# Deeper prefetch of expert input rows, per-bank finish of the combine accumulation, and retimed row collection in the MoE stage

A Trainium2 kernel in raw Bass, reviewed for correctness before it was run.

## The reference

~~~python
import numpy as np
import jax
import jax.numpy as jnp
def _softmax(x, axis=-1):
    return jax.nn.softmax(x, axis=axis)
def _gelu(x):
    return jax.nn.gelu(x, approximate=True)
def _silu(x):
    return jax.nn.silu(x)
def _sigmoid(x):
    return jax.nn.sigmoid(x)
def _layernorm(x, axis=-1, eps=1e-05):
    m = jnp.mean(x, axis=axis, keepdims=True)
    v = jnp.var(x, axis=axis, keepdims=True)
    return (x - m) / jnp.sqrt(v + eps)
def _scatter_add(tgt, idx, src, axis=0):
    return tgt.at[idx].add(src)
def _segment_sum(src, seg, n):
    return jax.ops.segment_sum(src, seg, n)
kernel_name = 'mk_xattn_ffn_d1_seqx_r8_f8f17d'
def setup_inputs(seed: int=0):
    np.random.seed(seed)
    _w = jnp.asarray
    def _rec_inputs():
        import jax
        import jax.numpy as jnp
        _rk = jax.random.key(seed)
        x = -0.0002928 + 1 * jax.random.normal(jax.random.fold_in(_rk, 1), (2, 256, 256), jnp.float32)
        _lenS = 256 - jax.random.randint(jax.random.fold_in(_rk, 7), (2,), 0, max(1, 256 // 4) + 1, jnp.int32)
        _lenS2 = 512 - jax.random.randint(jax.random.fold_in(_rk, 8), (2,), 0, max(1, 512 // 4) + 1, jnp.int32)
        _ctx_512P = jax.random.normal(jax.random.fold_in(_rk, 11), (2, 16, 64), jnp.float32)
        _ctx_512c = jax.random.dirichlet(jax.random.fold_in(_rk, 511), 0.3 * jnp.ones((16,), jnp.float32), (2, 512))
        _ctx_512t = jnp.einsum('bsk,bkd->bsd', _ctx_512c, _ctx_512P)
        _ctx_512t = _ctx_512t * jax.lax.rsqrt(jnp.mean(jnp.square(_ctx_512t)) + 1e-12) * 0.953939
        ctx_512 = 0.000227908 + 0.99994 * (_ctx_512t + 0.3 * jax.random.normal(jax.random.fold_in(_rk, 611), (2, 512, 64), jnp.float32))
        return (x, ctx_512)
    x, ctx_512 = _rec_inputs()
    def _L0_xattn_setup():
        import jax, jax.numpy as jnp
        import numpy as np
        B, S, L = (2, 128, 128)
        DIM_Q, H, K, D_C, D_CQ, R = (256, 16, 128, 64, 192, 64)
        def _rope_tables(length, dim):
            inv = 1.0 / 10000.0 ** (jnp.arange(0, dim, 2, dtype=jnp.float32) / dim)
            f = jnp.arange(length, dtype=jnp.float32)[:, None] * inv[None, :]
            sin = jnp.repeat(jnp.sin(f), 2, axis=-1)
            cos = jnp.repeat(jnp.cos(f), 2, axis=-1)
            return (sin, cos)
        def _rotate_half(x):
            half = x.shape[-1] // 2
            return jnp.concatenate([-x[..., half:], x[..., :half]], axis=-1)
        def _apply_rope(x, sin, cos):
            return x * cos + _rotate_half(x) * sin
        key = jax.random.key(seed)
        ks = jax.random.split(key, 8)
        return {'hidden_q': jax.random.normal(ks[0], (B, S, DIM_Q), jnp.float32), 'kv_c': jax.random.normal(ks[1], (B, L, D_C), jnp.float32), 'Wq': jax.random.normal(ks[2], (H * K, DIM_Q), jnp.float32) / np.sqrt(DIM_Q).astype(np.float32), 'w_kc_q': jax.random.normal(ks[3], (H, K, D_CQ), jnp.float32) / np.sqrt(K).astype(np.float32), 'w_kc_kv': jax.random.normal(ks[4], (H, K, D_C), jnp.float32) / np.sqrt(K).astype(np.float32), 'W_qr': jax.random.normal(ks[5], (H, D_CQ, R), jnp.float32) / np.float32(np.sqrt(D_CQ) * np.sqrt(R)), 'W_kr': jax.random.normal(ks[6], (H, D_C, R), jnp.float32) / np.sqrt(D_C).astype(np.float32), 'Wo': jax.random.normal(ks[7], (DIM_Q, H * K), jnp.float32) / np.sqrt(H * K).astype(np.float32)}
    _L0_xattn_all = _L0_xattn_setup()
    _L0_xattn_in = {k: v for k, v in _L0_xattn_all.items() if k in ('Wq', 'w_kc_q', 'w_kc_kv', 'W_qr', 'W_kr', 'Wo')}
    del _L0_xattn_all
    def _L0_ffn_setup():
        import jax, jax.numpy as jnp
        from jax import lax
        import numpy as np
        B, S, H = (1, 256, 256)
        E = 32
        G = 4
        TOPK_GROUP = 2
        TOP_K = 4
        SCALE = 2.5
        MOE_I = 128
        def _noaux_tc_gate(x_flat, gate_weight, bias):
            T = x_flat.shape[0]
            logits = x_flat.astype(jnp.float32) @ gate_weight.T
            scores = jax.nn.sigmoid(logits)
            scores_for_choice = scores + bias
            grp = scores_for_choice.reshape(T, G, E // G)
            group_scores = lax.top_k(grp, 2)[0].sum(-1)
            gidx = lax.top_k(group_scores, TOPK_GROUP)[1]
            gmask = jax.nn.one_hot(gidx, G, dtype=scores.dtype).sum(1)
            smask = jnp.repeat(gmask, E // G, axis=1)
            masked = jnp.where(smask > 0, scores_for_choice, 0.0)
            topk_idx = lax.top_k(masked, TOP_K)[1]
            tw = jnp.take_along_axis(scores, topk_idx, axis=1)
            tw = tw / (tw.sum(-1, keepdims=True) + 1e-20) * SCALE
            return (topk_idx, tw)
        def _swiglu(x, w_gate, w_up, w_down):
            return jax.nn.silu(x @ w_gate.T) * (x @ w_up.T) @ w_down.T
        key = jax.random.key(seed)
        ks = jax.random.split(key, 9)
        w_scale = 0.02
        return {'hidden_states': jax.random.normal(ks[0], (B, S, H), jnp.float32), 'gate_weight': jax.random.normal(ks[1], (E, H), jnp.float32) * w_scale, 'e_score_correction_bias': jnp.zeros((E,), jnp.float32), 'w1': jax.random.normal(ks[2], (E, MOE_I, H), jnp.float32) * w_scale, 'w3': jax.random.normal(ks[3], (E, MOE_I, H), jnp.float32) * w_scale, 'w2': jax.random.normal(ks[4], (E, H, MOE_I), jnp.float32) * w_scale, 'ws1': jax.random.normal(ks[5], (MOE_I, H), jnp.float32) * w_scale, 'ws3': jax.random.normal(ks[6], (MOE_I, H), jnp.float32) * w_scale, 'ws2': jax.random.normal(ks[7], (H, MOE_I), jnp.float32) * w_scale}
    _L0_ffn_all = _L0_ffn_setup()
    _L0_ffn_in = {k: v for k, v in _L0_ffn_all.items() if k in ('gate_weight', 'e_score_correction_bias', 'w1', 'w3', 'w2', 'ws1', 'ws3', 'ws2')}
    del _L0_ffn_all
    return {'x': x, 'ctx_512': ctx_512, 'L0_xattn_Wq': _L0_xattn_in['Wq'], 'L0_xattn_w_kc_q': _L0_xattn_in['w_kc_q'], 'L0_xattn_w_kc_kv': _L0_xattn_in['w_kc_kv'], 'L0_xattn_W_qr': _L0_xattn_in['W_qr'], 'L0_xattn_W_kr': _L0_xattn_in['W_kr'], 'L0_xattn_Wo': _L0_xattn_in['Wo'], 'L0_ffn_gate_weight': _L0_ffn_in['gate_weight'], 'L0_ffn_e_score_correction_bias': _L0_ffn_in['e_score_correction_bias'], 'L0_ffn_w1': _L0_ffn_in['w1'], 'L0_ffn_w3': _L0_ffn_in['w3'], 'L0_ffn_w2': _L0_ffn_in['w2'], 'L0_ffn_ws1': _L0_ffn_in['ws1'], 'L0_ffn_ws3': _L0_ffn_in['ws3'], 'L0_ffn_ws2': _L0_ffn_in['ws2']}
def reference(x, ctx_512, L0_xattn_Wq, L0_xattn_w_kc_q, L0_xattn_w_kc_kv, L0_xattn_W_qr, L0_xattn_W_kr, L0_xattn_Wo, L0_ffn_gate_weight, L0_ffn_e_score_correction_bias, L0_ffn_w1, L0_ffn_w3, L0_ffn_w2, L0_ffn_ws1, L0_ffn_ws3, L0_ffn_ws2):
    import jax
    import jax.numpy as jnp
    def _L0_xattn_ref(hidden_q, kv_c, Wq, w_kc_q, w_kc_kv, W_qr, W_kr, Wo):
        import jax, jax.numpy as jnp
        import numpy as np
        B, S, L = (2, 128, 128)
        DIM_Q, H, K, D_C, D_CQ, R = (256, 16, 128, 64, 192, 64)
        def _rope_tables(length, dim):
            inv = 1.0 / 10000.0 ** (jnp.arange(0, dim, 2, dtype=jnp.float32) / dim)
            f = jnp.arange(length, dtype=jnp.float32)[:, None] * inv[None, :]
            sin = jnp.repeat(jnp.sin(f), 2, axis=-1)
            cos = jnp.repeat(jnp.cos(f), 2, axis=-1)
            return (sin, cos)
        def _rotate_half(x):
            half = x.shape[-1] // 2
            return jnp.concatenate([-x[..., half:], x[..., :half]], axis=-1)
        def _apply_rope(x, sin, cos):
            return x * cos + _rotate_half(x) * sin
        Bv, Sv, _ = hidden_q.shape
        _, Lv, _ = kv_c.shape
        q_hk = (hidden_q @ Wq.T).reshape(Bv, Sv, H, K)
        q_big = jnp.einsum('bshk,hkq->bshq', q_hk, w_kc_q)
        sin_q, cos_q = _rope_tables(Sv, D_CQ)
        q_big = _apply_rope(q_big, sin_q[None, :, None, :], cos_q[None, :, None, :])
        sin_k, cos_k = _rope_tables(Lv, D_C)
        kv_r = _apply_rope(kv_c, sin_k[None], cos_k[None])
        q_r = jnp.einsum('bshq,hqr->bhsr', q_big, W_qr)
        k_r = jnp.einsum('bld,hdr->bhlr', kv_r, W_kr)
        scores = jnp.einsum('bhsr,bhlr->bhsl', q_r, k_r)
        attn = jax.nn.softmax(scores, axis=-1)
        ctx_c = jnp.einsum('bhsl,bld->bhsd', attn, kv_r)
        ctx_lat = jnp.einsum('bhsd,hkd->bhsk', ctx_c, w_kc_kv)
        ctx = ctx_lat.transpose(0, 2, 1, 3).reshape(Bv, Sv, H * K)
        return ctx @ Wo.T
    def _L0_ffn_ref(hidden_states, gate_weight, e_score_correction_bias, w1, w3, w2, ws1, ws3, ws2):
        import jax, jax.numpy as jnp
        from jax import lax
        import numpy as np
        B, S, H = (1, 256, 256)
        E = 32
        G = 4
        TOPK_GROUP = 2
        TOP_K = 4
        SCALE = 2.5
        MOE_I = 128
        def _noaux_tc_gate(x_flat, gate_weight, bias):
            T = x_flat.shape[0]
            logits = x_flat.astype(jnp.float32) @ gate_weight.T
            scores = jax.nn.sigmoid(logits)
            scores_for_choice = scores + bias
            grp = scores_for_choice.reshape(T, G, E // G)
            group_scores = lax.top_k(grp, 2)[0].sum(-1)
            gidx = lax.top_k(group_scores, TOPK_GROUP)[1]
            gmask = jax.nn.one_hot(gidx, G, dtype=scores.dtype).sum(1)
            smask = jnp.repeat(gmask, E // G, axis=1)
            masked = jnp.where(smask > 0, scores_for_choice, 0.0)
            topk_idx = lax.top_k(masked, TOP_K)[1]
            tw = jnp.take_along_axis(scores, topk_idx, axis=1)
            tw = tw / (tw.sum(-1, keepdims=True) + 1e-20) * SCALE
            return (topk_idx, tw)
        def _swiglu(x, w_gate, w_up, w_down):
            return jax.nn.silu(x @ w_gate.T) * (x @ w_up.T) @ w_down.T
        b, s, h = hidden_states.shape
        x = hidden_states.reshape(-1, h)
        T = x.shape[0]
        topk_idx, topk_w = _noaux_tc_gate(x, gate_weight, e_score_correction_bias)
        combine = jnp.zeros((T, E), x.dtype).at[jnp.arange(T)[:, None], topk_idx].add(topk_w)
        def body(acc, packed):
            w1e, w3e, w2e, ce = packed
            return (acc + ce[:, None] * _swiglu(x, w1e, w3e, w2e), None)
        routed, _ = lax.scan(body, jnp.zeros_like(x), (w1, w3, w2, combine.T))
        shared = _swiglu(x, ws1, ws3, ws2)
        return (routed + shared).reshape(b, s, h)
    x = x + _L0_xattn_ref(_layernorm(x, axis=-1), ctx_512, L0_xattn_Wq, L0_xattn_w_kc_q, L0_xattn_w_kc_kv, L0_xattn_W_qr, L0_xattn_W_kr, L0_xattn_Wo)
    x = x + _L0_ffn_ref(_layernorm(x, axis=-1), L0_ffn_gate_weight, L0_ffn_e_score_correction_bias, L0_ffn_w1, L0_ffn_w3, L0_ffn_w2, L0_ffn_ws1, L0_ffn_ws3, L0_ffn_ws2)
    return x
_drawn_inputs = setup_inputs
def setup_inputs(seed=0):
    import zlib
    import numpy as np
    out = dict(_drawn_inputs(seed))
    spreads = {'L0_ffn_e_score_correction_bias': (0.0, 0.539)}
    factors = {'L0_ffn_gate_weight': 4.904,
     'L0_ffn_w1': 3.979,
     'L0_ffn_w3': 3.903,
     'L0_ffn_w2': 3.916,
     'L0_ffn_ws1': 5.034,
     'L0_ffn_ws3': 4.941,
     'L0_ffn_ws2': 4.962}
    for name, (base, spread) in spreads.items():
        noise = np.random.default_rng([zlib.crc32(name.encode()), seed]).standard_normal(out[name].shape)
        drawn = base * np.exp(spread * noise) if base else spread * noise
        out[name] = jnp.asarray(drawn.astype(out[name].dtype))
    for name, factor in factors.items():
        out[name] = (out[name] * factor).astype(out[name].dtype)
    return out
~~~

## The kernel before

This version passed the check below.

Parts that the change does not touch are left out, as marked.

~~~python
from contextlib import ExitStack
import numpy as np
import concourse.bass as bass
from concourse import mybir
ALU = mybir.AluOpType
ACT = mybir.ActivationFunctionType
AX = mybir.AxisListType
F32 = mybir.dt.float32
F32R = mybir.dt.float32r
U32 = mybir.dt.uint32
P = 128
B, S, D = 2, 256, 256
L, DC = 512, 64
H, K, R, CQ = 16, 128, 64, 192
T = B * S
TT = T // P
ND = D // P
LC = L // P
HALF = CQ // 2
E, G, GE, TOPG, TOPK, I = 32, 4, 8, 2, 4, 128
SCALE = 2.5
EPS = 1e-5
HG = 4
NG = H // HG
NPG = HG // 2
NP = H // 2
NQT = 3
TAIL = 2 * HALF - P
REST = HALF - TAIL
WM = HG * (D + CQ)
WG = NPG * NQT * P + NPG * P
WN = HG * (DC + D)
WGRP = WM + WG + WN
TILES = H * B * (S // P)
TPG = TILES // NG
WE = 2 * ND * I + D
NX = E + 1
BLK = 64
NU = E
DIR = 12
NG_U = NU - DIR
XG, XS, YS, GS = 4, 4, 4, 4
NK = TT * TOPK
C_LT, C_ONE, C_IOTA, C_PAD, C_VAL, C_TS, C_TI, C_END = 0, P, P + E, P + E + BLK, P + 2 * E + BLK, P + 2 * E + BLK + NK, \
    P + 3 * E + BLK + NK, P + 4 * E + BLK + NK
C_OV, C_END = C_END, C_END + E
SPL_M = 3
GRPS = TILES // 4
QR, PR = 3, 4
LOOK, ALAG, CLAG = 2, 5, 7
PACE = 3
BY_V = (1, 3)
def build(nc, x, ctx_kv, w_attn, w_gate, gate_bias, w_exp, rope_q, rope_kv, ident_in, iota_in, w_sh, moe_c, iota_t, xn_dram, y_dram, out):
    with ExitStack() as stack:
        def sb(name, shape, dt=F32):
            return stack.enter_context(nc.sbuf_tensor(name, shape, dt))
        def sem(name):
            return stack.enter_context(nc.semaphore(name))
        x_sb = sb("x_sb", [P, TT, D])
        xn = sb("xn", [P, TT, D])
        xnT = sb("xnT", [P, 2, ND, T], F32R)
        nmat = sb("nmat", [P, NP, D])
        rope = sb("rope", [P, NQT, 2, S])
        rtmp = sb("rtmp", [P, 4, T])
        kdup = sb("kdup", [P, 2, B * L], F32R)
        prob = sb("prob", [P, 3, L])
        pT = sb("pT", [P, PR, LC, S])
        ctmp = sb("ctmp", [P, 2, S])
        ctT = sb("ctT", [P, NP, T])
# ... lines 70 to 104 left out
        found = sb("found", [P, E])
        idx = sb("idx", [P, 2, NU], U32)
        eo = sb("eo", [P, E], U32)
        place = sb("place", [P, 2, NK], U32)
# ... lines 109 to 117 left out
        def sb_early(name, shape, dt=F32):
            return early.enter_context(nc.sbuf_tensor(name, shape, dt))
# ... lines 120 to 127 left out
        bank = [stack.enter_context(nc.psum_tensor(f"bank{i}", [P, 512], F32)) for i in range(8)]
# ... lines 129 to 144 left out
        cnt_ps = bank[7][0:E, 0:E]
        inv_ps = bank[7][0:BLK, 0:2 * NU]
        xt_ps = bank[3]
        hu_ps = bank[0:2]
        gt_ps = bank[6]
        acc_ps = (bank[4], bank[7])
        sw_ps = bank[7][0:BLK, D:D + 2 * DIR]
        yu_ps = (bank[2], bank[5])
        def half_of(g):
# ... lines 154 to 169 left out
        def woT(g, i):
            a = half_of(g) + WM + WG + HG * DC + i * D
            return wring[:, a:a + D]
        m_v = msplit[:, 0:2 * ND * NPG * NQT * P].rearrange("p (s d j k n) -> p s d j k n", s=2, d=ND, j=NPG, k=NQT)
        moe = kvtab[:, :, :, :].rearrange("p n a c -> p (n a c)")
        rt_flat = rtmp[:, :, :].rearrange("p a t -> p (a t)")
        w_shared = rt_flat[:, 0:WE]
        xT_f = kvr[:, :, :, :].rearrange("p n a c -> p (n a c)").rearrange("p (d t) -> p d t", d=ND)
        xraw_T = pT[:, :, :, :].rearrange("p r c s -> p (r c s)")[:, 0:ND * T].rearrange("p (d t) -> p d t", d=ND)
        lgT = masked[:, :, :].rearrange("p t e -> p (t e)")
        eq_v = prob[:, 0, :]
        sh_s, sh_g = prob[:, 1, :], prob[:, 2, :]
        ct_flat = ctT[:, :, :].rearrange("p n t -> p (n t)")
        ones = xnT[:, :, :, :].rearrange("p a d t -> p (a d t)")
        one_ov, one_st = ones[:, 0:T], ones[:, T:2 * T]
        one_both = ones[:, 0:2 * T].rearrange("p (s i e) -> p s i e", s=2, e=E)
        one_r = ones[:, 2 * T:4 * T].rearrange("p (i r) -> p i r", r=BLK)
        sel_a, sel_b, em_a = ct_flat[:, 4 * T:5 * T], ct_flat[:, 5 * T:6 * T], ct_flat[:, 6 * T:6 * T + T // 2]
        xg = rope[:, :, :, :].rearrange("p k a s -> p (k a) s")
        xTu = nmat[:, 0:XS, :].rearrange("p r (d q) -> p r d q", d=ND)
        yu = nmat[:, XS:XS + YS, :]
        kv_flat = kv[:, :, :].rearrange("p n c -> p (n c)")
        su = kv_flat[:, 0:2 * I].rearrange("p (r n) -> p r n", r=2)
        gu = kv_flat[:, 2 * I:4 * I].rearrange("p (r n) -> p r n", r=2)
        gTu = ctmp[:, :, :].rearrange("p a s -> p (a s)")[:, 0:GS * P].rearrange("p (r n) -> p r n", r=GS)
        one_hot = kdup[:, :, :].rearrange("p a t -> p (a t)").rearrange("p (r i t) -> p r i t", r=2, i=2)
        yd = xnT[:, :, :, :].rearrange("p a d t -> p (a d t)").rearrange("p (r i a d) -> p r i a d", r=2, i=2, a=2)
        tokens = rt_flat[:, 2 * T:3 * T]
        w_both = ct_flat[:, 6 * T:6 * T + 2 * NK * DIR].rearrange("p (s i e) -> p s i e", s=2, e=DIR)
        w_ov, w_st = w_both[:, 0, :, :], w_both[:, 1, :, :]
        y4 = ctT[:, :, :].rearrange("p n t -> p (n t)").rearrange("p (t k d) -> p t k d", t=TT, k=TOPK)
        iota_over = moe[:, C_OV:C_END]
        lower, ones_e, iota_b = moe[:, C_LT:C_ONE], moe[:, C_ONE:C_IOTA], moe[:, C_IOTA:C_PAD]
        pad_row, val_row = moe[:, C_PAD:C_VAL], moe[:, C_VAL:C_TS]
        tri_s, tri_i = moe[0:E, C_TS:C_TI], moe[0:E, C_TI:C_OV]
        probs = [prob[:, 0, :], prob[:, 1, :], prob[:, 2, :], xn[:, 0:2, :].rearrange("p t d -> p (t d)")]
        wide = xn[:, 2:4, :].rearrange("p t (s m) -> p t s m", s=2)
# ... lines 207 to 213 left out
        d_sh = sem("d_sh"); d_moe = sem("d_moe"); d_xn = [sem(f"d_xn{i}") for i in range(TT)]
        d_xg = [sem(f"d_xg{i}") for i in range(XG)]; d_yu = [sem(f"d_yu{i}") for i in range(YS // 2)]
        d_y4 = [sem(f"d_y4{i}") for i in range(TT * TOPK)]
        d_out = sem("d_out")
# ... lines 218 to 226 left out
        s_mm = sem("s_mm"); s_max = sem("s_max"); s_exp = sem("s_exp"); s_inv = sem("s_inv")
        t_mm = sem("t_mm"); t_out = sem("t_out"); t_outv = sem("t_outv")
        r_mm = sem("r_mm"); s_wide = sem("s_wide"); pv_mm = sem("pv_mm"); c_half = sem("c_half"); c_sum = sem("c_sum")
        o_mm = sem("o_mm"); x1_done = sem("x1_done"); x1_stat = sem("x1_stat"); x2_std = sem("x2_std"); x2_mv = sem("x2_mv"); x2_n = sem("x2_n")
        y_mm = sem("y_mm"); y_fa = sem("y_fa"); n_mm = sem("n_mm"); n_ev = sem("n_ev"); rs_done = sem("rs_done"); lg_n = sem("lg_n")
        gs_mm = sem("gs_mm"); gate_c = sem("gate_c")
        lgT_mm = sem("lgT_mm"); lgT_ev = sem("lgT_ev"); lg_mm = sem("lg_mm"); lg_sc = sem("lg_sc")
        sh1_mm = sem("sh1_mm"); sh3_mm = sem("sh3_mm"); sh_silu = sem("sh_silu"); sh_gated = sem("sh_gated")
        sh_mm = sem("sh_mm"); sh_sum = sem("sh_sum")
        em_done = sem("em_done"); cnt_mm = sem("cnt_mm"); rank_mm = sem("rank_mm"); ov_done = sem("ov_done")
        base_mm = sem("base_mm"); cmp_done = sem("cmp_done"); eo_mm = sem("eo_mm"); eo_done = sem("eo_done")
        st_done = sem("st_done"); ov_one = sem("ov_one"); r_done = sem("r_done")
        inv_mm = sem("inv_mm"); idx_done = sem("idx_done")
        placed = sem("placed")
        xt_mm = sem("xt_mm"); xt_ev = sem("xt_ev"); hu_mm = sem("hu_mm"); su_done = sem("su_done"); gu_done = sem("gu_done")
        gt_mm = sem("gt_mm"); gt_ev = sem("gt_ev"); yu_mm = sem("yu_mm"); yu_ev = sem("yu_ev")
        fill_in = sem("fill_in"); q_own = sem("q_own"); q_swap = sem("q_swap")
        d_iota = sem("d_iota"); w_one = sem("w_one"); sw_mm = sem("sw_mm"); sw_done = sem("sw_done")
        oh_done = sem("oh_done"); yd_hi = sem("yd_hi"); acc_mm = sem("acc_mm")
        fin = sem("fin")
        PLAN = [
            {2: "M0", 3: "M1", 4: "-P0 -P1 -P2 A0", 5: "-N0 -N1", 6: "B0", 7: "C0 G0", 8: "M2 M3", 9: "A1 G1", 10: "B1 R0 R1 R2", 11: "C1", 13: "N0", 15: "P0 P1 P2"},
            {0: "-N1", 3: "M0 M1", 6: "A0 B0 M2", 7: "G0 M3 C0", 9: "z0 A1 B1", 10: "R0 R1 R2", 11: "C1", 12: "G1", 14: "P0 P1", 15: "P2 N0"},
            {1: "-N1", 2: "M0", 3: "M1", 6: "A0 B0", 7: "M2 C0", 8: "G0 M3", 10: "A1 B1", 11: "R0 R1 R2 C1", 13: "N0", 14: "G1", 15: "N1"},
            {0: "-P0 -P1 -P2", 2: "O0 O1 O2 O3", 8: "O4", 11: "S0", 15: "O5 O6"},
        ]
        def steps(t):
            g = t // TPG
            for s in PLAN[g].get(t % TPG, "").split():
                yield (g, s[1], int(s[2])) if s[0] == "-" else (g + 1, s[0], int(s[1]))
        PROLOGUE = [(0, s[0], int(s[1])) for s in "W6 M0 W2 X0 M1 W3 A0 B0 x0 G0 C0 M2 W5 z0 M3 R0 K0 R1 R2 A1 B1 C1 G1".split()]
        SEQ = PROLOGUE + [s for t in range(TILES) for s in steps(t)]
        USED = [s for s in SEQ if s[1] in "MGABCN" or (s[1] in "RP" and s[2] == NQT - 1)]
        USE = {s: u for u, s in enumerate(USED)}
        BY_DVE = [(NPG * g + i, "xyz".index(kind)) for g, kind, i in SEQ if kind in "xyz"]
        BY_POOL = [(p, k) for p in range(NP) for k in range(NQT) if (p, k) not in BY_DVE]
        TURNED = [s for s in USED if s[1] in "ABC"]
        def use(g, kind, i):
            return USE[g, kind, i]
        N_DONE = [max(use(g, kind, i) for kind, i in (("N", 1), ("M", HG - 1), ("G", 1))) + 1 for g in range(NG)]
        Q_DONE = [[max(use(g, kind, j) for kind in "ABC") + 1 for j in range(NPG)] for g in range(NG)]
        def await_out(eng, t):
            n, r = divmod(t, 4)
            k = len([i for i in range(r + 1) if i in BY_V])
            if r + 1 > k or n:
                eng.wait_ge(t_out, (4 - len(BY_V)) * n + r + 1 - k)
            if k or (n and BY_V):
                eng.wait_ge(t_outv, len(BY_V) * n + k)
        def m_parts(u, i):
            src = work[u % 2][:, 0:ND * CQ].rearrange("p (d a n) -> p d a n", d=ND, a=2)
# ... lines 277 to 282 left out
        def rope_tile(eng, link, g, j, k, scratch):
            if g >= 1:
                eng.wait_ge(wk_full, use(g - 1, "RP"[j], 2) + 1)
            own, other = abuf[:, j, k, :], abuf[:, j, NQT + k, :]
            cos = rope[:, k, 0, :].unsqueeze(1).to_broadcast([P, B, S])
            sin = rope[:, k, 1, :].unsqueeze(1).to_broadcast([P, B, S])
            t0, t1 = rtmp[:, scratch, :], rtmp[:, scratch + 1, :]
            eng.tensor_tensor(t0.rearrange("p (b s) -> p b s", b=B), own.rearrange("p (b s) -> p b s", b=B), cos, ALU.mult)
# ... lines 291 to 298 left out
        def await_ropes(eng):
            eng.wait_ge(rope_p, len(BY_POOL))
            if BY_DVE:
                eng.wait_ge(rope_a, len(BY_DVE))
        @block.sync
        def _(sp):
# ... lines 305 to 316 left out
            sp.dma_start(kvtab[:, :, :, :], rope_kv).then_inc(d_kv, 16)
            sp.dma_start(rope[:, :, :, :], rope_q).then_inc(d_rope, 16)
            load_group(0, "g")
            load_group(0, "n")
# ... lines 321 to 359 left out
            for j in range(NG_U // 2):
                sp.wait_ge(yu_ev, j + 1)
                r = 2 * j % YS
                sp.dma_start(y_dram[2 * j * P:(2 * j + 2) * P, :].rearrange("(r p) d -> p r d", r=2), yu[:, r:r + 2, :]) \
                  .then_inc(d_yu[j % (YS // 2)], 16)
            for tt in range(TT):
                sp.wait_ge(fin, tt + 1)
# ... lines 367 to 369 left out
        def _(pe):
# ... lines 371 to 388 left out
            def step(g, kind, i):
# ... lines 390 to 418 left out
                elif kind in "RP":
# ... lines 420 to 428 left out
                    else:
                        pe.matmul(work[u % 2][:, :], gmat[:, j, i, :], roped[:, j, i, :],
                                  start=False, stop=True, skip_group_check=True).then_inc(wk_full, 1)
                elif kind == "W":
                    fill(i)
# ... lines 434 to 446 left out
                elif kind == "O":
                    pe.wait_ge(wk_out, len(USED))
                    pe.wait_ge(q_lo, NP)
                    pe.wait_ge(c_sum, 2 * i + 2)
# ... lines 451 to 485 left out
            def attend(n):
# ... lines 487 to 490 left out
                for lc in range(LC):
                    for hh in range(2):
                        mm = pe.matmul(pv_ps[hh * DC:(hh + 1) * DC, 0:S], kvr[:, b * LC + lc, 0, :],
                                       pT[:, (2 * n + hh) % PR, lc, :], start=(lc == 0), stop=(lc == LC - 1))
                        if lc == LC - 1:
                            mm.then_inc(pv_mm, 1)
# ... lines 497 to 502 left out
            for t in range(TILES):
# ... lines 504 to 506 left out
                n, late = divmod(t - ALAG, 4)
                if late == 0 and n >= 0:
                    attend(n)
                if late == 1 and n >= 0:
                    quotients(n)
                for s in steps(t):
# ... lines 513 to 532 left out
            def keep_busy(n):
                for _ in range(n):
                    pe.matmul(bank[0][:, :], kdup[:, 0, 0:P], kdup[:, 0, 0:L], start=True, stop=True)
            def logits_T(k):
                for dc in range(ND):
                    for tt in range(2 * k, 2 * k + 2):
                        mm = pe.matmul(lgT_ps[tt * E:(tt + 1) * E, :], gateT[:, dc, :], xraw_T[:, dc, tt * P:(tt + 1) * P],
                                       start=(dc == 0), stop=(dc == ND - 1))
                mm.then_inc(lgT_mm, 1)
            def slot_weights():
                pe.wait_ge(w_one, 2)
                for k in range(NK):
                    mm = pe.matmul(sw_ps, f(one_r[:, k, :]), w_both[:, :, k, :], start=(k == 0), stop=(k == NK - 1))
                mm.then_inc(sw_mm, 1)
            def combine(p):
                pe.wait_ge(yu_ev, NG_U // 2 + p + 1)
                pe.wait_ge(oh_done, p + 1)
                for i in range(2):
                    for hl in range(2):
                        for tt in range(TT):
                            mm = pe.matmul(acc_ps[tt // 2][:, (tt % 2) * D:(tt % 2 + 1) * D],
                                           one_hot[:, p % 2, i, tt * P:(tt + 1) * P], yd[:, p % 2, i, hl, :],
                                           start=(p == 0 and i == 0 and hl == 0 and tt % 2 == 0),
                                           stop=(p == DIR // 2 - 1 and i == 1 and hl == 1 and tt % 2 == 1), skip_group_check=True)
                mm.then_inc(acc_mm, 1)
            def x_rows(j):
                if j >= 1:
                    pe.wait_ge(xt_ev, j)
                for u in (2 * j, 2 * j + 1):
                    pe.wait_ge(d_xg[u % XG], 16 * (u // XG + 1))
                    for dc in range(ND):
                        mm = pe.transpose(xt_ps[:, (u % 2 * ND + dc) * P:(u % 2 * ND + dc + 1) * P],
                                          xg[:, u % XG, dc * P:(dc + 1) * P], ident[:, :])
                mm.then_inc(xt_mm, 1)
            def hidden(j):
                pe.wait_ge(xt_ev, j + 1)
                if j >= 2:
                    pe.wait_ge(gu_done, j - 1)
                for u in (2 * j, 2 * j + 1):
                    for dc in range(ND):
                        for s, w in enumerate((over_w[u], u * WE)):
                            mm = pe.matmul(hu_ps[j % 2][s * BLK:(s + 1) * BLK, (u % 2) * 2 * I:(u % 2 + 1) * 2 * I],
                                           xTu[:, u % XS, dc, s * BLK:(s + 1) * BLK],
                                           wall[:, bass.ds(w + dc * 2 * I, 2 * I)], start=(dc == 0), stop=(dc == ND - 1))
                mm.then_inc(hu_mm, 1)
            def g_rows(j):
                pe.wait_ge(gu_done, j + 1)
# ... lines 580 to 584 left out
            def out_rows(j):
# ... lines 586 to 588 left out
                if j >= 2:
                    pe.wait_ge(yu_ev, j - 1)
                for u in (2 * j, 2 * j + 1):
                    for s, w in enumerate((over_w[u], u * WE)):
                        mm = pe.matmul(yu_ps[j % 2][s * BLK:(s + 1) * BLK, (u % 2) * D:(u % 2 + 1) * D],
                                       gTu[:, u % GS, s * BLK:(s + 1) * BLK],
                                       wall[:, bass.ds(w + 2 * ND * I, D)], start=True, stop=True)
                mm.then_inc(yu_mm, 1)
            def shared_hidden(w, signal):
                for dc in range(ND):
# ... lines 599 to 601 left out
            def shared_out(k):
                for tt in range(2 * k, 2 * k + 2):
                    mm = pe.matmul(sy_ps[k][:, (tt % 2) * D:(tt % 2 + 1) * D], sh_g[:, tt * P:(tt + 1) * P],
                                   w_shared[:, 2 * ND * I:2 * ND * I + D], start=True, stop=True)
                mm.then_inc(sh_mm, 1)
            for k in range(TT // 2):
# ... lines 608 to 624 left out
            for tt in range(TT - 1):
                pe.matmul(rank_ps[:, (tt + 1) * E:], ones_e[:, 0:1].to_broadcast([P, P]),
                          emask[:, tt, :].unsqueeze(1).to_broadcast([P, TT - 1 - tt, E]),
                          start=(tt == 0), stop=False, skip_group_check=True)
            mm = pe.matmul(rank_ps, lower, emask[:, :, :].rearrange("p t e -> p (t e)"), start=False, stop=True,
                           skip_group_check=True)
            mm.then_inc(rank_mm, 1)
            pe.wait_ge(ov_done, 1)
            pe.matmul(base_ps, over[0:E, 2, 0:1].to_broadcast([E, P]), tri_s, start=True, stop=True).then_inc(base_mm, 1)
            pe.matmul(incl_ps, tri_i, over[0:E, 2, :], start=True, stop=True).then_inc(base_mm, 1)
            pe.wait_ge(cmp_done, 1)
            pe.matmul(eo_ps, ones_e[0:E, :], found[0:E, :], start=True, stop=True).then_inc(eo_mm, 1)
            keep_busy(9)
            pe.wait_ge(eo_done, 1)
            over_w = []
            for u in range(0, NU, 8):
                _, regs = nc.values_load_multi_w_load_instructions(
                    eo[0:1, u:u + 8], [mybir.EngineType.PE], min_val=0, max_val=(E - 1) * WE,
# ... lines 643 to 656 left out
            pe.wait_ge(d_ws, 16 * E)
            for j in range(NU // 2 + 3):
                if j == 1:
                    hidden(0)
                if j < NU // 2:
                    x_rows(j)
                if j == 0:
                    pe.wait_ge(sh_gated, 1)
                    shared_out(0)
                if j == 1:
                    shared_out(1)
                    slot_weights()
                if 2 <= j < NU // 2 + 2:
                    g_rows(j - 2)
                if 2 <= j <= NU // 2:
                    hidden(j - 1)
                if j == NU // 2 + 1:
                    out_rows(j - 2)
                if j - 3 >= NG_U // 2:
                    combine(j - 3 - NG_U // 2)
                if 2 <= j < NU // 2 + 1:
                    out_rows(j - 2)
        @block.scalar
        def _(act):
            act.wait_ge(ln_mv, TT)
            act.activation(std[:, 0:TT, 0], mv[:, 0:TT, 1], ACT.Sqrt, bias=epsc[:, :]).then_inc(ln_std, 1)
            act.activation(warm[:, 0:1], epsc[:, :], ACT.Exp)
            def step(g, kind, i):
                if kind in "MGABCN":
                    u = use(g, kind, i)
                    act.wait_ge(wk_full, u + 1)
                if kind == "M":
                    if g >= 1:
                        act.wait_ge(wk_full, Q_DONE[g - 1][i // 2])
                    parts = m_parts(u, i)
                    for dst, _, src in parts[:-1]:
                        act.copy(dst, src)
                    act.copy(parts[-1][0], parts[-1][2]).then_inc(wk_out, 1)
                elif kind == "G":
                    if g >= 1:
                        act.wait_ge(wk_full, use(g - 1, "RP"[i], 2) + 1)
                    act.copy(gmat[:, i, :, :].rearrange("p k n -> p (k n)"), work[u % 2][:, 0:NQT * P]).then_inc(wk_out, 1)
                elif kind == "N":
                    act.copy(nmat[:, NPG * g + i, :], work[u % 2][:, 0:D]).then_inc(wk_out, 1)
                elif kind in "ABC":
                    k = "ABC".index(kind)
                    if g >= 1:
                        await_roped(act, NPG * (g - 1) + i, k)
                    act.copy(abuf[:, i, k, :], work[u % 2][:, :]).then_inc(q_own, 1)
                    act.copy(abuf[0:TAIL, i, NQT + k, :], work[u % 2][TAIL:P, :]).then_inc(wk_out, 1)
                elif kind in "RP" and i == NQT - 1:
                    p = NPG * g + "RP".index(kind)
                    u = use(g, kind, i)
# ... lines 710 to 713 left out
                    act.copy(qsp[R:P, p % QR, 1, :], work[u % 2][R:P, :]).then_inc(wk_out, 1)
                elif kind == "X":
                    act.wait_ge(xT_mm, 1)
                    for dc in range(ND):
                        act.copy(xnT[:, 0, dc, :], t_ps[dc][:, :]).then_inc(xT_hi, 1)
                elif kind == "K":
                    act.wait_ge(kT_mm, 1)
                    for n in range(2):
# ... lines 722 to 728 left out
            def prob_out(t):
                hb = t // 2
                act.wait_ge(t_mm, t + 1)
                if hb >= PR:
                    act.wait_ge(pv_mm, 2 * ((hb - PR) // 2) + 2)
                act.copy(pT[:, hb % PR, :, (t % 2) * P:(t % 2 + 1) * P],
                         t_ps[t % 2][:, :].rearrange("p (c q) -> p c q", c=LC)).then_inc(t_out, 1)
            def quotient_rows(n):
# ... lines 737 to 783 left out
            def x_evict(j):
                act.wait_ge(xt_mm, j + 1)
                if j >= XS // 2:
                    act.wait_ge(hu_mm, j - XS // 2 + 1)
                r = 2 * j % XS
                act.copy(xTu[:, r:r + 2, :, :].rearrange("p r d q -> p (r d q)"), xt_ps[:, :]).then_inc(xt_ev, 1)
            def gT_evict(j):
                act.wait_ge(gt_mm, j + 1)
                if j >= GS // 2:
                    act.wait_ge(yu_mm, j - GS // 2 + 1)
                r = 2 * j % GS
                act.copy(gTu[:, r:r + 2, :].rearrange("p r n -> p (r n)"), gt_ps[:, 0:2 * P]).then_inc(gt_ev, 1)
            def silu(j):
                act.wait_ge(hu_mm, j + 1)
                if j >= 1:
                    act.wait_ge(gu_done, j)
                act.activation(su[:, :, :], hu_ps[j % 2][:, :].rearrange("p (r n) -> p r n", r=2)[:, :, 0:I], ACT.Silu) \
                   .then_inc(su_done, 1)
            def weighted_high(p):
                j = NG_U // 2 + p
                act.wait_ge(yu_mm, j + 1)
                act.wait_ge(sw_done, 2)
                if p >= 2:
                    act.wait_ge(acc_mm, p - 1)
                for i in range(2):
                    last = act.activation(yd[:, p % 2, i, 0, :], yu_ps[j % 2][:, i * D:(i + 1) * D], ACT.Copy,
                                          scale=wslot[:, 2 * p + i:2 * p + i + 1])
                last.then_inc(yd_hi, 1)
            for j in range(NU // 2 + 2):
                if j < NU // 2:
# ... lines 814 to 821 left out
        def _(dve):
# ... lines 823 to 880 left out
            def row_max(t):
                dve.wait_ge(s_mm, t + 1)
                dve.tensor_reduce(nmax[:, t:t + 1], s_ps[t % 3][:, :], AX.X, ALU.max, negate=True).then_inc(s_max, 1)
            def inverse(n):
                dve.wait_ge(s_exp, 4 * n + 4)
# ... lines 886 to 1025 left out
            def places():
# ... lines 1027 to 1035 left out
                link(dve.scalar_tensor_tensor(topw[:, 0, :, :].rearrange("p t k -> p (t k)"), placef[:, 1, :], float(NG_U * P),
                                              topw[:, 1, :, :].rearrange("p t k -> p (t k)"), ALU.is_lt, ALU.mult))
                dve.tensor_scalar(place[:, 1, :], placef[:, 1, :], float(NG_U * P - 1), None, ALU.min).then_inc(placed, 1)
            def weight_ones():
                tw = topw[:, 1, :, :].rearrange("p t k -> p (t k)")
                link(dve.scalar_tensor_tensor(vals[:, :], pick[:, :], 4096.0, tw, ALU.is_ge, ALU.mult))
                dve.tensor_tensor(w_st, eq_v.rearrange("p (i e) -> p i e", e=E)[:, :, NG_U:NU],
                                  vals[:, :].unsqueeze(2).to_broadcast([P, NK, DIR]), ALU.mult).then_inc(w_one, 1)
                link(dve.tensor_tensor(w_ov, iota_over[:, NG_U:NU].unsqueeze(1).to_broadcast([P, NK, DIR]),
                                       pickr[:, 1, :].unsqueeze(2).to_broadcast([P, NK, DIR]), ALU.is_equal))
                dve.tensor_tensor(w_ov, w_ov, tw.unsqueeze(2).to_broadcast([P, NK, DIR]), ALU.mult).then_inc(w_one, 1)
                link(dve.tensor_copy(tokf[:, :], idx[:, 1, NG_U:NU]))
            def hot_rows(p):
                if p == 0:
                    dve.wait_ge(d_iota, 16)
                    dve.wait_ge(sw_mm, 1)
                    for n in range(2):
                        dve.tensor_copy(wslot[n * BLK:(n + 1) * BLK, :], sw_ps[:, n * DIR:(n + 1) * DIR]).then_inc(sw_done, 1)
                    dve.wait_ge(sw_done, 2)
                if p >= 2:
                    dve.wait_ge(acc_mm, p - 1)
                for i in range(2):
                    mm = dve.tensor_scalar(one_hot[:, p % 2, i, :], tokens, tokf[:, 2 * p + i:2 * p + i + 1], None, ALU.is_equal)
                mm.then_inc(oh_done, 1)
            def weighted_rows(p):
                j = NG_U // 2 + p
                dve.wait_ge(yu_mm, j + 1)
                if p >= 2:
                    dve.wait_ge(acc_mm, p - 1)
                dve.wait_ge(yd_hi, p + 1)
                for i in range(2):
                    last = dve.scalar_tensor_tensor(yd[:, p % 2, i, 1, :], yu_ps[j % 2][:, i * D:(i + 1) * D], wslot[:, 2 * p + i:2 * p + i + 1],
                                                    yd[:, p % 2, i, 0, :].bitcast(F32), ALU.mult, ALU.subtract)
                last.then_inc(yu_ev, 1)
            def add_rows(lo, hi):
                for i in range(lo, hi):
# ... lines 1072 to 1075 left out
            def tables():
                dve.wait_ge(inv_mm, 1)
                for n in range(2):
                    last = dve.tensor_copy(stage[n * BLK:(n + 1) * BLK, :], inv_ps[:, n * NU:(n + 1) * NU])
                link(last)
                link(dve.scalar_tensor_tensor(found[:, :], stage[:, :], 0.0, pad_row, ALU.is_equal, ALU.mult))
# ... lines 1082 to 1089 left out
            def y_evict(j):
                dve.wait_ge(yu_mm, j + 1)
                r = 2 * j % YS
                if j >= YS // 2:
                    dve.wait_ge(d_yu[j % (YS // 2)], 16 * (j // (YS // 2)))
                dve.tensor_copy(yu[:, r:r + 2, :].rearrange("p r n -> p (r n)"), yu_ps[j % 2][:, :]).then_inc(yu_ev, 1)
            dve.wait_ge(d_gate, 48)
            dve.wait_ge(d_moe, 16)
# ... lines 1098 to 1109 left out
                    dve.tensor_tensor(x_sb[:, tt, :], sy_ps[k][:, (tt % 2) * D:(tt % 2 + 1) * D], x_sb[:, tt, :], ALU.add) \
                       .then_inc(sh_sum, 1)
            shared_sum(0)
            for j in range(1, NU // 2 + 2):
                if j <= NU // 2:
                    gated(j - 1)
                if j == 1:
                    shared_sum(1)
                if j - 2 >= NG_U // 2 - 1 and j - 1 - NG_U // 2 < DIR // 2:
                    hot_rows(j - 1 - NG_U // 2)
                if 2 <= j < NG_U // 2 + 2:
                    y_evict(j - 2)
                elif j >= 2:
                    weighted_rows(j - 2 - NG_U // 2)
                if j - 4 >= NG_U // 2:
                    p = j - 4 - NG_U // 2
                    add_rows(PACE * p, PACE * (p + 1))
            add_rows(PACE * (DIR // 2 - 2), NK)
            dve.wait_ge(acc_mm, DIR // 2)
            for tt in range(TT):
                dve.tensor_tensor(x_sb[:, tt, :], acc_ps[tt // 2][:, (tt % 2) * D:(tt % 2 + 1) * D], x_sb[:, tt, :], ALU.add) \
                   .then_inc(fin, 1)
        @block.gpsimd
        def _(pool):
            links = [0]
            def link(ins):
                links[0] += 1
                ins.then_inc(chain_p, 1)
                pool.wait_ge(chain_p, links[0])
            pool.wait_ge(d_kv, 32)
            hd = DC // 2
            for b in range(B):
                rows = slice(b * LC, (b + 1) * LC)
                pool.tensor_tensor(kvr[:, rows, 0, :], kv[:, rows, :], kvtab[:, :, 0, :], ALU.mult)
                pool.tensor_tensor(kvr[:, rows, 1, 0:hd], kv[:, rows, hd:DC], kvtab[:, :, 1, 0:hd], ALU.mult)
                link(pool.tensor_tensor(kvr[:, rows, 1, hd:DC], kv[:, rows, 0:hd], kvtab[:, :, 1, hd:DC], ALU.mult))
            link(pool.tensor_tensor(kvr[:, :, 0, :], kvr[:, :, 0, :], kvr[:, :, 1, :], ALU.add))
            pool.tensor_copy(kvr[:, :, 1, :], kvr[:, :, 0, :]).then_inc(kv_roped, 1)
            def ropes(g, j):
                p = NPG * g + j
                for k in range(NQT):
                    if (p, k) in BY_DVE:
                        continue
                    pool.wait_ge(wk_out, use(g, "ABC"[k], j) + 1)
                    pool.wait_ge(q_swap, TURNED.index((g, "ABC"[k], j)) + 1)
                    rope_tile(pool, link, g, j, k, 2).then_inc(rope_p, 1)
                    await_roped(pool, p, k)
            pool.wait_ge(d_rope, 16)
            for g in range(NG):
                for j in range(NPG):
                    ropes(g, j)
            def gather(u):
                if u >= XG:
                    pool.wait_ge(xt_mm, (u - XG) // 2 + 1)
                pool.indirect_dma_start(xg[:, u % XG, :], None, xn_dram, bass.IndirectOffsetOnAxis(idx[:, 1, u:u + 1], 0)) \
                    .then_inc(d_xg[u % XG], 16)
            def collect(tt, k):
                i = tt * TOPK + k
                pool.indirect_dma_start(y4[:, tt, k, :], None, y_dram, bass.IndirectOffsetOnAxis(place[:, 1, i:i + 1], 0)) \
                    .then_inc(d_y4[i], 16)
            for tt in range(TT):
                pool.wait_ge(d_xn[tt], 16)
            pool.wait_ge(idx_done, 1)
            for u in range(XG):
                gather(u)
            for u in range(XG, NU):
                gather(u)
            pool.wait_ge(placed, 1)
            for r in range(YS // 2):
                pool.wait_ge(d_yu[r], 16 * (NG_U // YS))
            G2 = NG_U // 2
            gates = {0: (acc_mm, 1), 1: (yu_mm, G2 + 2), 3: (hu_mm, G2 + 4), 5: (yu_mm, G2 + 3), 6: (hu_mm, G2 + 5), 8: (yu_mm, G2 + 4),
                     9: (hu_mm, G2 + 6), 11: (yu_mm, G2 + 5)}
            for i in range(NK):
                if i in gates:
                    pool.wait_ge(*gates[i])
                collect(*divmod(i, TOPK))
def rope_tables(length, dim):
    inv = (np.float32(1.0) / np.float32(10000.0) ** (np.arange(0, dim, 2, dtype=np.float32) / np.float32(dim)))
    f = np.arange(length, dtype=np.float32)[:, None] * inv.astype(np.float32)[None, :]
    return np.repeat(np.sin(f), 2, axis=-1), np.repeat(np.cos(f), 2, axis=-1)
def tile_rows():
    own = [[(h, a * HALF + i) for a in range(2) for i in range(TAIL)] for h in range(2)]
    rest = [(h, a * HALF + TAIL + i) for a in range(2) for h in range(2) for i in range(REST)]
    return [np.array(t) for t in (own[0], own[1], rest)]
def kernel(x, ctx_512, L0_xattn_Wq, L0_xattn_w_kc_q, L0_xattn_w_kc_kv, L0_xattn_W_qr, L0_xattn_W_kr, L0_xattn_Wo,
           L0_ffn_gate_weight, L0_ffn_e_score_correction_bias, L0_ffn_w1, L0_ffn_w3, L0_ffn_w2, L0_ffn_ws1,
           L0_ffn_ws3, L0_ffn_ws2):
    import concourse.bacc as bacc
    from concourse.bass_utils import run_bass_kernel_spmd
    a = np.asarray
# ... lines 1201 to 1257 left out
    aps = [nc.dram_tensor(f"in_{n}", v.shape, mybir.dt.from_np(v.dtype), kind="ExternalInput").ap()
           for n, v in arrays.items()]
    xn_dram = nc.dram_tensor("xn_rows", (T, D), F32, kind="Internal").ap()
    y_dram = nc.dram_tensor("y_rows", (NG_U * P, D), F32, kind="Internal").ap()
    out = nc.dram_tensor("out_rows", (T, D), F32, kind="ExternalOutput").ap()
# ... lines 1263 to 1266 left out
~~~

## The change

The change lets GpSimd run sixteen row gathers ahead of the TensorE transposes instead of four, by moving the gather ring from the rope table's space to the larger, by then idle, probability buffer `pT`. The last combine step is split by output tile, so VectorE can add the first PSUM bank while TensorE still accumulates into the second. With the gathers finished earlier, the `collect` DMAs start after the slot weights have been read, and new pacing gates interleave them with the last experts.

~~~diff
--- before.py
+++ after.py
@@ -38,9 +38,9 @@
 BLK = 64
 NU = E
 DIR = 12
 NG_U = NU - DIR
-XG, XS, YS, GS = 4, 4, 4, 4
+XG, XS, YS, GS = 16, 4, 4, 4
 NK = TT * TOPK
 C_LT, C_ONE, C_IOTA, C_PAD, C_VAL, C_TS, C_TI, C_END = 0, P, P + E, P + E + BLK, P + 2 * E + BLK, P + 2 * E + BLK + NK, \
     P + 3 * E + BLK + NK, P + 4 * E + BLK + NK
 C_OV, C_END = C_END, C_END + E
@@ -184,9 +184,9 @@
         one_ov, one_st = ones[:, 0:T], ones[:, T:2 * T]
         one_both = ones[:, 0:2 * T].rearrange("p (s i e) -> p s i e", s=2, e=E)
         one_r = ones[:, 2 * T:4 * T].rearrange("p (i r) -> p i r", r=BLK)
         sel_a, sel_b, em_a = ct_flat[:, 4 * T:5 * T], ct_flat[:, 5 * T:6 * T], ct_flat[:, 6 * T:6 * T + T // 2]
-        xg = rope[:, :, :, :].rearrange("p k a s -> p (k a) s")
+        xg = pT[:, :, :, :].rearrange("p r c s -> p (r c) s")
         xTu = nmat[:, 0:XS, :].rearrange("p r (d q) -> p r d q", d=ND)
         yu = nmat[:, XS:XS + YS, :]
         kv_flat = kv[:, :, :].rearrange("p n c -> p (n c)")
         su = kv_flat[:, 0:2 * I].rearrange("p (r n) -> p r n", r=2)
@@ -241,9 +241,9 @@
         xt_mm = sem("xt_mm"); xt_ev = sem("xt_ev"); hu_mm = sem("hu_mm"); su_done = sem("su_done"); gu_done = sem("gu_done")
         gt_mm = sem("gt_mm"); gt_ev = sem("gt_ev"); yu_mm = sem("yu_mm"); yu_ev = sem("yu_ev")
         fill_in = sem("fill_in"); q_own = sem("q_own"); q_swap = sem("q_swap")
         d_iota = sem("d_iota"); w_one = sem("w_one"); sw_mm = sem("sw_mm"); sw_done = sem("sw_done")
-        oh_done = sem("oh_done"); yd_hi = sem("yd_hi"); acc_mm = sem("acc_mm")
+        acc_end = sem("acc_end"); oh_done = sem("oh_done"); yd_hi = sem("yd_hi"); acc_mm = sem("acc_mm")
         fin = sem("fin")
         PLAN = [
             {2: "M0", 3: "M1", 4: "-P0 -P1 -P2 A0", 5: "-N0 -N1", 6: "B0", 7: "C0 G0", 8: "M2 M3", 9: "A1 G1", 10: "B1 R0 R1 R2", 11: "C1", 13: "N0", 15: "P0 P1 P2"},
             {0: "-N1", 3: "M0 M1", 6: "A0 B0 M2", 7: "G0 M3 C0", 9: "z0 A1 B1", 10: "R0 R1 R2", 11: "C1", 12: "G1", 14: "P0 P1", 15: "P2 N0"},
@@ -551,11 +551,21 @@
                     for hl in range(2):
                         for tt in range(TT):
                             mm = pe.matmul(acc_ps[tt // 2][:, (tt % 2) * D:(tt % 2 + 1) * D],
                                            one_hot[:, p % 2, i, tt * P:(tt + 1) * P], yd[:, p % 2, i, hl, :],
-                                           start=(p == 0 and i == 0 and hl == 0 and tt % 2 == 0),
-                                           stop=(p == DIR // 2 - 1 and i == 1 and hl == 1 and tt % 2 == 1), skip_group_check=True)
+                                           start=(p == 0 and i == 0 and hl == 0 and tt % 2 == 0), stop=False, skip_group_check=True)
                 mm.then_inc(acc_mm, 1)
+            def combine_last(p):
+                pe.wait_ge(yu_ev, NG_U // 2 + p + 1)
+                pe.wait_ge(oh_done, p + 1)
+                for tt in range(TT):
+                    for i in range(2):
+                        for hl in range(2):
+                            mm = pe.matmul(acc_ps[tt // 2][:, (tt % 2) * D:(tt % 2 + 1) * D],
+                                           one_hot[:, p % 2, i, tt * P:(tt + 1) * P], yd[:, p % 2, i, hl, :],
+                                           start=False, stop=(i == 1 and hl == 1 and tt % 2 == 1), skip_group_check=True)
+                    if tt % 2 == 1:
+                        mm.then_inc(acc_end, 1)
             def x_rows(j):
                 if j >= 1:
                     pe.wait_ge(xt_ev, j)
                 for u in (2 * j, 2 * j + 1):
@@ -671,9 +681,11 @@
                 if 2 <= j <= NU // 2:
                     hidden(j - 1)
                 if j == NU // 2 + 1:
                     out_rows(j - 2)
-                if j - 3 >= NG_U // 2:
+                if j == NU // 2 + 2:
+                    combine_last(DIR // 2 - 1)
+                elif j - 3 >= NG_U // 2:
                     combine(j - 3 - NG_U // 2)
                 if 2 <= j < NU // 2 + 1:
                     out_rows(j - 2)
         @block.scalar
@@ -1124,10 +1136,10 @@
                 if j - 4 >= NG_U // 2:
                     p = j - 4 - NG_U // 2
                     add_rows(PACE * p, PACE * (p + 1))
             add_rows(PACE * (DIR // 2 - 2), NK)
-            dve.wait_ge(acc_mm, DIR // 2)
             for tt in range(TT):
+                dve.wait_ge(acc_end, tt // 2 + 1)
                 dve.tensor_tensor(x_sb[:, tt, :], acc_ps[tt // 2][:, (tt % 2) * D:(tt % 2 + 1) * D], x_sb[:, tt, :], ALU.add) \
                    .then_inc(fin, 1)
         @block.gpsimd
         def _(pool):
@@ -1169,18 +1181,17 @@
                     .then_inc(d_y4[i], 16)
             for tt in range(TT):
                 pool.wait_ge(d_xn[tt], 16)
             pool.wait_ge(idx_done, 1)
-            for u in range(XG):
-                gather(u)
-            for u in range(XG, NU):
+            for u in range(NU):
                 gather(u)
             pool.wait_ge(placed, 1)
             for r in range(YS // 2):
-                pool.wait_ge(d_yu[r], 16 * (NG_U // YS))
+                pool.wait_ge(d_yu[r], 16 * len(range(r, NG_U // 2, YS // 2)))
             G2 = NG_U // 2
-            gates = {0: (acc_mm, 1), 1: (yu_mm, G2 + 2), 3: (hu_mm, G2 + 4), 5: (yu_mm, G2 + 3), 6: (hu_mm, G2 + 5), 8: (yu_mm, G2 + 4),
-                     9: (hu_mm, G2 + 6), 11: (yu_mm, G2 + 5)}
+            pool.wait_ge(sw_mm, 1)
+            gates = {3: (hu_mm, G2 + 3), 5: (yu_mm, G2 + 2), 6: (hu_mm, G2 + 4), 8: (yu_mm, G2 + 3), 9: (hu_mm, G2 + 5), 11: (yu_mm, G2 + 4),
+                     12: (hu_mm, G2 + 6), 14: (yu_mm, G2 + 5)}
             for i in range(NK):
                 if i in gates:
                     pool.wait_ge(*gates[i])
                 collect(*divmod(i, TOPK))
~~~

## The check

The check is the build for the chip, then a run in the instruction-level simulator with its race detector on. The run must end, and the outputs must be finite and agree with the reference within bounds. The ways it can end:

A. it passes
B. a data race: two accesses to the same memory (SBUF, PSUM or DRAM) that nothing orders, a PSUM bank conflict among them
C. a semaphore race: a wait that different increments can meet, or an increment or clear that is not ordered with a wait and can change what the wait sees
D. deadlock or hang: instructions wait on each other for ever, whether the build finds the cycle, the simulator stops, or the run times out
E. NaN or inf turns up in an output or on the way
F. wrong values: finite, but they differ from the reference by more than the check allows
G. a read of memory that was never written or still holds another tile's data, or an access out of bounds
H. the build refuses the kernel: no space, an operand or instruction that the hardware rules do not allow, or a check of the builder such as low-precision accumulation
I. the chip stops the program with an error

## The review, before the run

**Gather ring in `pT` (highest risk).** `pT` is `[P, 4, 4, 256]` F32, so `"p r c s -> p (r c) s"` yields exactly 16 slots of 256, the old dtype and width. Slots 0–3 coincide with `xraw_T` (`0:ND * T` = 1024 columns). All slots were probability tiles read by `attend`.

Pool's first gather follows `pool.wait_ge(idx_done, 1)`. In `tables()` VectorE first waits on `inv_mm`, which TensorE raises after the attention matmuls and `logits_T`. The writers of `pT` and `xraw_T` were themselves waited on by those TensorE reads. The chain therefore covers every visible user.

The remaining doubt is a later reader in omitted lines. `shared_hidden` is the candidate, but it needs normalized x, and `xT_f` in `kvr` is the view for that.

**Ring reuse.** Gather 16 overwrites slot 0 after `xt_mm >= (16-16)//2+1 = 1`, which `x_rows(0)` raises after reading rows 0 and 1. Gather 31 waits for 8, and `x_rows(7)` reads slots 14 and 15.

`d_xg` now has 16 semaphores with two DMAs each. PE waits for 16, then `16 * (u // XG + 1)` = 32. The second DMA on a semaphore is issued only after PE has passed the first wait, so no two increments compete.

**Collects into `y4`.** `y4` covers all 4096 columns of `ctT`. `w_both` occupies 3072–3456, in slots 12 and 13. Its last reader is `slot_weights`, which increments `sw_mm`, and `pool.wait_ge(sw_mm, 1)` orders that read before any collect. Dropping `(acc_mm, 1)` loses nothing there. `em_a` shares the `w_both` space and is finished before it. The selector scratch at 2048–3072 belongs to the routing work, ahead of `placed` and `w_one`.

The y rows in DRAM are complete: `len(range(r, 10, 2))` is 5 for both r, the old value 20 // 4.

**Deadlock over the new gates.** `hu_mm` and `yu_mm` both reach 16; the gates ask at most 16 and 15. VectorE reaches `add_rows(3, 6)` at j=15, after `gated(14)` and `weighted_rows(3)`, which already need `hu_mm` 15 and `yu_mm` 14. Collects 3–5 ask only 13 and 12.

At j=16, `hu_mm` 16 and `yu_mm` 15 are passed, against gates 14 and 13. At j=17, `yu_mm` 16 is passed, against 15 and 14. The tail's gates 16 and 15 are then met too. Collects 0–2 have no gate of their own, and the gathers ahead of them need only `xt_mm` 8. No cycle.

**Combine counts.** `combine` runs for p=0..4 at j=13..17, and `combine_last(5)` at j=18. `acc_mm` ends at 5; its visible waits ask at most `p - 1` = 4. `combine_last` waits for `yu_ev` 16 (10 evictions plus 6 weighted) and `oh_done` 6, both reached.

**PSUM.** At p=0, start is raised on tt=0 and tt=2 only, once for bank 4 and once for bank 7. The other halves find clear bits and overwrite, as before. The last pass uses `start=False`, and each tile's (i, hl) order is unchanged, so the sums are the same.

`acc_end` rises after tt=1 and tt=3. VectorE waits `tt // 2 + 1`, so it reads bank 4 while TensorE writes bank 7. The Trainium skill's page "PSUM — Partial Sum Buffer" makes collisions a matter of the same bank and quadrant, so this overlap is allowed.

**Output.** `fin` still counts four, and `x_sb` tiles are stored as before.

**Resources.** Thirteen semaphores are added. The visible lists plus a generous estimate of the omitted ones come to about 190 of 256. SBUF use is unchanged. Sixteen gathers of 128 rows are a modest descriptor load.

**Least trusted place:** the aliasing of `pT` slots 0–3 with `xraw_T`, since some of its users are not shown.

Chances: A 90%, B 4%, C 1%, D 1.5%, E 0.3%, F 1%, G 0.5%, H 1.5%, I 0.2%.

Forecast: A.

## The result

The version passed the check. It also gave the right result on a Trainium2 chip.

## An earlier try

An earlier version of this change failed with a data race:

~~~text
PsumBankConflict: PSUM bank conflict (core 0): DVE READ(bank4) and the earlier PE WRITE(bank4) both use PSUM bank 4, partitions 0-31, and nothing orders them: the earlier instruction is PE instruction #1335 and engine DVE is only synchronized with PE instructions through #1331. Two engines may not access one 2048-byte PSUM bank within the same 32-partition quadrant at the same time, reads included and whether or not their bytes overlap (here partitions 0-127 on PE and 0-127 on DVE): the bank is one single-ported RAM per partition and the hardware does not arbitrate. On trn2 the NEFF runs to completion and NRT reports TRAINIUM_NC_ERROR_TYPE_PSUM_COLLISION (NRT_EXEC_COMPLETED_WITH_ERR, code 1004), a colliding read can return corrupted data and a colliding Activation or DVE write is mostly dropped; measured for every pairing of a PE write, an Activation read or write and a DVE read or write in one block, clean across quadrants and across banks. Order the two with a semaphore wait, or put them on different banks. (neuron-cc's scheduler fences such pairs, in a pass concourse does not run; Tile serializes the accesses to each PSUM bank.)
[cut]
~~~

From that version to this one:

~~~diff
--- before.py
+++ after.py
@@ -236,19 +236,19 @@
         em_done = sem("em_done"); cnt_mm = sem("cnt_mm"); rank_mm = sem("rank_mm"); ov_done = sem("ov_done")
         base_mm = sem("base_mm"); cmp_done = sem("cmp_done"); eo_mm = sem("eo_mm"); eo_done = sem("eo_done")
         st_done = sem("st_done"); ov_one = sem("ov_one"); r_done = sem("r_done")
         inv_mm = sem("inv_mm"); idx_done = sem("idx_done")
         placed = sem("placed")
         xt_mm = sem("xt_mm"); xt_ev = sem("xt_ev"); hu_mm = sem("hu_mm"); su_done = sem("su_done"); gu_done = sem("gu_done")
         gt_mm = sem("gt_mm"); gt_ev = sem("gt_ev"); yu_mm = sem("yu_mm"); yu_ev = sem("yu_ev")
         fill_in = sem("fill_in"); q_own = sem("q_own"); q_swap = sem("q_swap")
         d_iota = sem("d_iota"); w_one = sem("w_one"); sw_mm = sem("sw_mm"); sw_done = sem("sw_done")
-        acc_tt = sem("acc_tt"); oh_done = sem("oh_done"); yd_hi = sem("yd_hi"); acc_mm = sem("acc_mm")
+        acc_end = sem("acc_end"); oh_done = sem("oh_done"); yd_hi = sem("yd_hi"); acc_mm = sem("acc_mm")
         fin = sem("fin")
         PLAN = [
             {2: "M0", 3: "M1", 4: "-P0 -P1 -P2 A0", 5: "-N0 -N1", 6: "B0", 7: "C0 G0", 8: "M2 M3", 9: "A1 G1", 10: "B1 R0 R1 R2", 11: "C1", 13: "N0", 15: "P0 P1 P2"},
             {0: "-N1", 3: "M0 M1", 6: "A0 B0 M2", 7: "G0 M3 C0", 9: "z0 A1 B1", 10: "R0 R1 R2", 11: "C1", 12: "G1", 14: "P0 P1", 15: "P2 N0"},
             {1: "-N1", 2: "M0", 3: "M1", 6: "A0 B0", 7: "M2 C0", 8: "G0 M3", 10: "A1 B1", 11: "R0 R1 R2 C1", 13: "N0", 14: "G1", 15: "N1"},
             {0: "-P0 -P1 -P2", 2: "O0 O1 O2 O3", 8: "O4", 11: "S0", 15: "O5 O6"},
         ]
         def steps(t):
             g = t // TPG
@@ -557,19 +557,20 @@
             def combine_last(p):
                 pe.wait_ge(yu_ev, NG_U // 2 + p + 1)
                 pe.wait_ge(oh_done, p + 1)
                 for tt in range(TT):
                     for i in range(2):
                         for hl in range(2):
                             mm = pe.matmul(acc_ps[tt // 2][:, (tt % 2) * D:(tt % 2 + 1) * D],
                                            one_hot[:, p % 2, i, tt * P:(tt + 1) * P], yd[:, p % 2, i, hl, :],
                                            start=False, stop=(i == 1 and hl == 1 and tt % 2 == 1), skip_group_check=True)
-                    mm.then_inc(acc_tt, 1)
+                    if tt % 2 == 1:
+                        mm.then_inc(acc_end, 1)
             def x_rows(j):
                 if j >= 1:
                     pe.wait_ge(xt_ev, j)
                 for u in (2 * j, 2 * j + 1):
                     pe.wait_ge(d_xg[u % XG], 16 * (u // XG + 1))
                     for dc in range(ND):
                         mm = pe.transpose(xt_ps[:, (u % 2 * ND + dc) * P:(u % 2 * ND + dc + 1) * P],
                                           xg[:, u % XG, dc * P:(dc + 1) * P], ident[:, :])
                 mm.then_inc(xt_mm, 1)
@@ -1131,19 +1132,19 @@
                 if 2 <= j < NG_U // 2 + 2:
                     y_evict(j - 2)
                 elif j >= 2:
                     weighted_rows(j - 2 - NG_U // 2)
                 if j - 4 >= NG_U // 2:
                     p = j - 4 - NG_U // 2
                     add_rows(PACE * p, PACE * (p + 1))
             add_rows(PACE * (DIR // 2 - 2), NK)
             for tt in range(TT):
-                dve.wait_ge(acc_tt, tt + 1)
+                dve.wait_ge(acc_end, tt // 2 + 1)
                 dve.tensor_tensor(x_sb[:, tt, :], acc_ps[tt // 2][:, (tt % 2) * D:(tt % 2 + 1) * D], x_sb[:, tt, :], ALU.add) \
                    .then_inc(fin, 1)
         @block.gpsimd
         def _(pool):
             links = [0]
             def link(ins):
                 links[0] += 1
                 ins.then_inc(chain_p, 1)
                 pool.wait_ge(chain_p, links[0])
~~~

## Which parts matter

Each of these was run through the same check:

- the change without its part at lines 1128 to 1130 (from `dve.wait_ge(acc_mm, DIR // 2)`) of the kernel before: deadlocked ("DeadlockException: Deadlock detected! / simulate(): machine quiescent with 9 timeline(s) still parked — deadlock: /   core 0 I-158: parked on SemWait { wait: SyncWait { sync_type: semaphore, id: 247, ant_name: Some("fin"), wait_mode: sem_ge_imm, wait_value: Some(1), wait_reg: None }, receive_overhead_ns: 0 }")
- the change without its part at lines 1173 to 1182 (from `for u in range(XG):`) of the kernel before: passed the check

## Why

**The bank handover at the end.** `combine_last` runs its loop by output tile: four matmuls (two `i`, two `hl`) for tt=0, then tt=1, 2 and 3. Tiles 0 and 1 are the two column halves of bank 4, and tiles 2 and 3 are those of bank 7. TensorE signals only under `if tt % 2 == 1:`, and VectorE waits `dve.wait_ge(acc_end, tt // 2 + 1)`. Both reads of bank 4 therefore wait for 1, after the last write there, and both reads of bank 7 wait for 2. TensorE may still write bank 7 while VectorE reads bank 4, which are different banks.

The earlier try decides this point. It signalled after every tile and VectorE waited `acc_tt` for `tt + 1`. VectorE could then read tile 0 while TensorE wrote tile 1, at other columns of the same bank. The detector reported bank 4, with VectorE synchronized only through #1331 and the conflicting write at #1335. That gap of four equals one tile's matmuls. Disjoint columns did not help, because the rule goes by bank and quadrant.

**The old counter.** `combine` runs for p=0 to 4 at j=13 to 17, so `acc_mm` ends at 5. At j=18 `combine_last(5)` raises only `acc_end`. The visible waits on `acc_mm` in the loops ask at most `p - 1` = 4.

The run that kept `dve.wait_ge(acc_mm, DIR // 2)` shows the slip. On VectorE that wait for 6 stands before the final loop, whose adds raise `fin`. On the sync engine `sp.wait_ge(fin, tt + 1)` comes before the output stores. VectorE would stay at 6 against 5, so `fin` stays 0, and the message shows a timeline parked on `fin` at value 1. VectorE's own wait is not in the printed text; it follows from the counts.

**The sums.** Every matmul in `combine_last` has `start=False`, and each tile keeps its `(i, hl)` order, so the sums are added in the same order as before. A second `start` on a bank would clear the written bits of the whole bank on the quadrants written, so that matmul, and the next one into the other half, would overwrite a partial sum instead of adding to it (not run).

**The gather ring.** `pT` gives exactly 16 slots of 256 columns. The first gather follows `pool.wait_ge(idx_done, 1)`. `tables()` waits on `inv_mm`. The lines that raise `inv_mm` and `idx_done` are left out, but by the data flow of the routing both come after TensorE's attention reads of `pT` and the `logits_T` reads of `xraw_T`. Gather 16 waits for `xt_mm` 1 and gather 31 for 8, the steps that read slots 0 and 15. Each `d_xg` semaphore carries two DMAs, and the second is issued only after TensorE has passed its first wait.

**The collect gates.** The version with the old Pool part also passed, so that part is not needed for correctness. The merged gather loop is the same sequence, and the `d_yu` threshold is 80 in both forms. The new `sw_mm` wait is also implied. Before any collect, Pool has waited for `xt_mm` 8, from `x_rows(7)` at j=7, while `slot_weights` runs at j=1 on the same TensorE queue.

**Not settled.** No run isolates the move to `pT`, the ring's depth or the `sw_mm` wait. That nothing in the left-out lines reads `pT` later rests on the passing check and the chip result. No time gained is shown.

## On a chip

The version gave the right result on a Trainium2 chip, so the simulator pass was borne out there. One good run does not try every timing; the ordering of the bank reads and the ring rests on the semaphores in the code, and the Trainium skill's page "PSUM — Partial Sum Buffer" says that the hardware does not arbitrate a collision.

## The review in hindsight

The forecast was right. The deciding step was "`acc_end` rises after tt=1 and tt=3. VectorE waits `tt // 2 + 1`, so it reads bank 4 while TensorE writes bank 7", the very point at which the earlier try failed. The count "`acc_mm` ends at 5" was also right, and the run that kept the old wait for 6 deadlocked as that count implies.

Two places can be sharpened. The review let `pool.wait_ge(sw_mm, 1)` carry the ordering of the `collect` DMAs against `w_both`. That is true, but the wait `xt_mm >= 8` before gather 31, which it had worked out itself, already covers this. The run with the old Pool part still had the gate `(acc_mm, 1)` before the first collect, so it shows that the old gates also pass, not that a kernel with neither wait would.

The resource line guessed "about 190 of 256" semaphores. The deadlock message gives `fin` the id 247. Where the ids start is not shown, but the headroom may be much smaller than stated, and that figure was an estimate rather than a count.

## What to carry to other kernels

When a PSUM result is handed over in pieces, place the signal at the end of the last write to each bank, not of each column slice, and check that the reader's wait value maps every slice to its bank. When the last trip of a loop moves to a new function with its own semaphore, recount the old semaphore's final value and look up every wait on it; one wait left at the old total hangs the kernel. For a deeper ring in borrowed memory, follow the first write back to the last read and the last write of each earlier view.
